# A change to a kernel

A Trainium2 kernel in raw Bass. Each change is traced through the code before it is run; then its result is given, and at the end why.

## The inputs

The reference program's inputs, by name, type and shape:

~~~text
x: float32 [8192, 128]
adj: float32 [8192, 8192]
L0_gnn_edge_index: int32 [2, 100]
L0_gnn_L: float32 [2, 2]
L0_gnn_mass: float32 [8192]
L0_gnn_evals0: float32 [64]
L0_gnn_evals1: float32 [128]
L0_gnn_diffusion_time: float32 [2, 128]
L1_gnn_Wq: float32 [128, 128]
L1_gnn_bq: float32 [128]
L1_gnn_Wk: float32 [128, 128]
L1_gnn_bk: float32 [128]
L1_gnn_Wv: float32 [128, 128]
L1_gnn_bv: float32 [128]
L1_gnn_Ws: float32 [128, 128]
L1_gnn_bs: float32 [128]
L1_gnn_Wb: float32 [384, 1]
~~~

## The kernel

This version passes the check below. Parts that the changes do not touch are left out, as marked.

~~~python
from contextlib import ExitStack
import numpy as np
import concourse.bass as bass
from concourse import mybir
F32 = mybir.dt.float32
BF16 = mybir.dt.bfloat16
U32 = mybir.dt.uint32
I32 = mybir.dt.int32
ALU = mybir.AluOpType
ACT = mybir.ActivationFunctionType
AX_X = mybir.AxisListType.X
P = 128
N = 8192
C = 128
T = N // P
V0, V1 = 64, 128
H, HC = 4, 32
BANK = 512
HALF = N // 2
NBUF = 4
EPS = 1e-5
SCALE = float(1.0 / np.sqrt(np.float32(HC)))
FAR = 1e30
CREDIT = 1
SEG = 1024
SEGS = HALF // SEG
NCAND = N // SEG * 8
SLOTS = [k - 1 for k, tiles in ((29, 1), (16, 1), (15, 1), (14, 2), (13, 4), (12, 4), (11, 7), (10, 8), (9, 9), (8, 9),
                            (7, 8), (6, 5), (5, 3), (4, 2)) for _ in range(tiles)]
assert len(SLOTS) == T and SLOTS == sorted(SLOTS, reverse=True)
FEWEST, NCLS = 4, 16
MOST = FEWEST + NCLS - 1
ROW = 260
YW = C + 1
AT_COL, AT_VAL, AT_ID = C, C + NCAND, C + 2 * NCAND
WIDE0 = [sum(SLOTS[:j]) + j for j in range(T + 1)]
RING = 3
WAYS_SLOTS = {ways: [sum(SLOTS[j % ways:j + 1:ways]) for j in range(T)] for ways in (2, RING)}
def runs(key):
    out = []
    for j in range(T):
        if j and key(j) == key(j - 1):
            out[-1][1] += 1
        else:
            out.append([j, 1])
    return out
def for_tiles(eng, body, ways, step=None, per=None, after=None):
    if ways == 2:
        parts = runs(lambda j: (SLOTS[j], SLOTS[min(j + 2, T - 1)], j >= T - 2, j < 4))
# ... lines 50 to 66 left out
class Steps:
    def __init__(self, eng, sem, carrier=None):
        self.eng, self.sem, self.base, self.turn, self.k, self.carrier = eng, sem, 0, None, 0, carrier
    def __call__(self, ins, carry=False):
        self.k += 1
        ins.then_inc(self.sem, 1)
        past = self.base if self.turn is None else self.turn * self.per + self.base
        self.eng.wait_ge(self.sem, past + self.k)
        if carry and self.turn is not None:
            self.eng.sem_inc(self.carrier, 1)
    def mark(self, ins):
        self.k += 1
        ins.then_inc(self.sem, 1)
        return self.k
    def need(self, place):
        past = self.base if self.turn is None else self.turn * self.per + self.base
        self.eng.wait_ge(self.sem, past + place)
    def enter(self, turn, per):
        self.base += self.k
        self.turn, self.per, self.k = turn, per, 0
    def leave(self, turns):
        assert self.k == self.per, (self.k, self.per)
        self.base += turns * self.per
        self.turn, self.k = None, 0
def build_program(nc, x, adj, mass, evals0, evals1, diff_time, Wq, bq, bq_row, Wk, bk, bk_row, Wv, bv, Ws, bs, Wb, out):
    with ExitStack() as ctx:
        def sb(name, shape, dt=F32):
            return ctx.enter_context(nc.sbuf_tensor(name, shape, dt))
        def sem(name):
            return ctx.enter_context(nc.semaphore(name))
        keep = nc.dram_tensor("kept_rows", [N, 2 * C], F32, kind="Internal").ap()
        records = nc.dram_tensor("records", [N, ROW], F32, kind="Internal").ap()
        y_table = nc.dram_tensor("y_table", [N, YW], F32, kind="Internal").ap()
        kv_table = nc.dram_tensor("kv_table", [N, 2 * C], F32, kind="Internal").ap()
        xsq_rows = nc.dram_tensor("xsq_rows", [N, 3 * C], F32, kind="Internal").ap()
        REC = T * ROW
# ... lines 103 to 105 left out
        rec = rec_all.rearrange("p (t w) -> p t w", w=ROW)
# ... lines 107 to 110 left out
        y_rows = arena[:, adj0 + N:].rearrange("p (t w) -> p t w", w=YW)
        scores = arena[:, adj0 + N:adj0 + 2 * N]
        free_at = [0]
        def carve(words):
            free_at[0] += words
            return arena[:, free_at[0] - words:free_at[0]]
        KMAX = SLOTS[0]
# ... lines 118 to 176 left out
        n_pos = sb("n_pos", [P, 2, T])
        n_neg = sb("n_neg", [P, 2, T])
        tri = sb("tri", [P, P], BF16)
        ones = sb("ones", [P, P], BF16)
        cls = sb("cls", [P, NCLS])
        limit = sb("limit", [P, NCLS])
        degree = sb("degree", [P, T])
        clipped = sb("clipped", [P, T])
        rank = sb("rank", [P, T])
        rank_u = sb("rank_u", [P, T], U32)
        bad = sb("bad", [P, 8])
# ... lines 188 to 207 left out
        diag = sb("diag", [P, T])
        small = sb("small", [P, 24])
        NHOT = NCLS * T
        hot = junk[1][:, 0:NHOT]
# ... lines 212 to 214 left out
        bank = [ctx.enter_context(nc.psum_tensor(f"bank{b}", [P, BANK], F32)) for b in range(8)]
# ... lines 216 to 222 left out
        y_scaled = sem("y_scaled")
        y_turned = [sem(f"y_turned{b}") for b in range(2)]
        y_copied = [sem(f"y_copied{b}") for b in range(2)]
# ... lines 226 to 257 left out
        N_CONST = 14
        N_READY = 2 * SEGS + 6 + 2 * NCLS
# ... lines 260 to 263 left out
        cand_ready = sem("cand_ready")
        cand_used = sem("cand_used")
        counted = sem("counted")
        const_ready = sem("const_ready")
        pool_step = sem("pool_step")
        hot_ready = sem("hot_ready")
        before_ready = sem("before_ready")
# ... lines 271 to 285 left out
        root_ready = sem("root_ready")
        row_ready = sem("row_ready")
        rowT_psum = sem("rowT_psum")
        rowT_ready = sem("rowT_ready")
        lin_ready = sem("lin_ready")
        lin_used = sem("lin_used")
        xsq_stored = [sem(f"xsq_stored{b}") for b in range(2)]
        kv_stored = [sem(f"kv_stored{b}") for b in range(2)]
        x_loaded = sem("x_loaded")
        y_half = sem("y_half")
        diag_loaded = sem("diag_loaded")
        own_added = sem("own_added")
        xsq_back = [sem(f"xsq_back{b}") for b in range(RING)]
        own_back = [sem(f"own_back{b}") for b in range(RING)]
        cols_back = [sem(f"cols_back{b}") for b in range(RING)]
        drawn2 = [sem(f"drawn2{b}") for b in range(RING)]
        drawn2_used = sem("drawn2_used")
        arg_ready = sem("arg_ready")
        e_ready = sem("e_ready")
# ... lines 305 to 335 left out
        def dense_pool(pool):
            with pool.Fori(0, T) as t:
                pool.wait_ge(var_ready, t + 1)
                pool.tensor_tensor(rstd[:], moments[:, 1:2], minus_half[:, 0:1], ALU.pow).then_inc(rstd_ready, 1)
            with pool.Fori(0, T) as t:
                pool.wait_ge(var2_ready, t + 1)
                pool.tensor_tensor(rstd[:], moments[:, 1:2], minus_half[:, 0:1], ALU.pow).then_inc(rstd2_ready, 1)
# ... lines 343 to 361 left out
        def dense_tensor(pe):
            with pe.Fori(0, T) as t:
                def add_group(j):
                    pe.wait_ge(turned_sbuf[j % 2], t * 8 + (j // 2 + 1) + CREDIT)
                    for i in range(4):
                        m = 4 * j + i
                        mm = pe.matmul(bank[2][:, 0:C], turned[j % 2][:, i * P:(i + 1) * P], y_rows[:, m, 0:C],
                                       start=m == 0, stop=m == T - 1)
                    mm.then_inc(turned_used[j % 2], 1)
                    return mm
                for j in range(16):
# ... lines 373 to 393 left out
            with pe.Fori(0, T) as t:
                pe.wait_ge(q_ready, t + 1)
                for h in range(H):
                    u = t * H + h
                    for j in range(16):
                        pe.wait_ge(s_masked[j % 2], u * 8 + j // 2 + CREDIT)
                        pe.matmul(bank[6 + j % 2][:], qz[:, h, :], kT[:, j * BANK:(j + 1) * BANK],
                                  start=True, stop=True).then_inc(s_psum[j % 2], 1)
                    def add_values(j):
                        pe.wait_ge(p_sbuf[j % 2], u * 8 + (j // 2 + 1) + CREDIT)
                        for i in range(4):
                            m = 4 * j + i
                            mm = pe.matmul(bank[2][:, 0:HC], turned[j % 2][:, i * P:(i + 1) * P],
                                           v_rows[:, m, h * HC:(h + 1) * HC], start=m == 0, stop=m == T - 1)
                        mm.then_inc(p_used[j % 2], 1)
                        return mm
                    pe.wait_ge(exp_ready, u + 1)
# ... lines 411 to 422 left out
        def dense_vector(dve, step):
            def normalise(src, dst, asked, given, count):
                step(dve.reduce_sum(moments[:, 0:1], src, AX_X))
                step(dve.tensor_scalar(moments[:, 0:1], moments[:, 0:1], 1.0 / C, None, ALU.mult))
                step(dve.tensor_scalar(centred[:], src, moments[:, 0:1], None, ALU.subtract))
                step(dve.scalar_tensor_tensor(out=squares[:], in0=centred[:], scalar=1.0, in1=centred[:],
                                              op0=ALU.mult, op1=ALU.mult, accum_out=moments[:, 1:2]))
                dve.tensor_scalar(moments[:, 1:2], moments[:, 1:2], 1.0 / C, EPS, ALU.mult, ALU.add).then_inc(asked, 1)
                dve.wait_ge(given, count)
                return dve.tensor_scalar(dst, centred[:], rstd[:], None, ALU.mult)
            with dve.Fori(0, T) as t:
# ... lines 434 to 446 left out
                dve.tensor_tensor(v_rows[:, t, :], bank[5][:, 2 * P:3 * P], b_all[:, 3 * C:], ALU.add)
                dve.tensor_tensor(kept[:, C:], bank[5][:, 3 * P:], b_all[:, 0:C], ALU.add).then_inc(kept_ready, 1)
                step.leave(T)
            for h in range(H):
                last = dve.memset(qz[:, h, :], 0.0)
            step(last)
            with dve.Fori(0, T) as t:
# ... lines 454 to 462 left out
                for h in range(H):
# ... lines 464 to 466 left out
                    for j in range(16):
                        dve.wait_ge(s_psum[j % 2], u * 8 + (j // 2 + 1))
                        dve.scalar_tensor_tensor(
                            out=scores[:, j * BANK:(j + 1) * BANK], in0=bank[6 + j % 2][:], scalar=SCALE,
                            in1=adj_buf[j // 8][:, (j % 8) * BANK:(j % 8 + 1) * BANK],
                            op0=ALU.mult, op1=ALU.add).then_inc(s_masked[j % 2], 1)
                    dve.wait_ge(s_masked[0], u * 8 + 8 + CREDIT)
                    dve.wait_ge(s_masked[1], u * 8 + 8 + CREDIT)
# ... lines 475 to 488 left out
                    dve.tensor_scalar(cat[:, 0:C].rearrange("p (c h) -> p h c", h=H)[:, h, :], bank[2][:, 0:HC],
                                      inv[:, h:h + 1], None, ALU.mult).then_inc(head_used, 1)
                dve.wait_ge(head_used, t * H + H + CREDIT)
                dve.wait_ge(kept_back, t * 16 + 16)
                dve.tensor_copy(cat[:, C:2 * C], kept_in[:, C:])
                step(dve.tensor_tensor(cat[:, 2 * C:], cat[:, 0:C], kept_in[:, C:], ALU.subtract))
                step(dve.tensor_tensor(prod[:], cat[:], Wb_rows[:], ALU.mult))
                dve.reduce_sum(beta[:, 0:1], prod[:], AX_X).then_inc(logit_ready, 1)
                dve.wait_ge(beta_ready, t + 1)
                step(dve.tensor_scalar(beta[:, 2:3], beta[:, 1:2], 1.0, None, ALU.add))
# ... lines 499 to 505 left out
        def at(first, turn, ways=2):
            return first + ways * turn
        def stored(first, turn, ways=2):
            return 16 * (first // ways) + 16 * turn
        def gathered(first, turn, ways):
            return 16 * SLOTS[first] * turn + 16 * WAYS_SLOTS[ways][first]
        def own_and_slots(first, turn, ways):
            return bass.ds(WIDE0[first] + ways * (SLOTS[first] + 1) * turn, SLOTS[first] + 1)
        def slots_of(first, turn, ways):
            return bass.ds(WIDE0[first] + 1 + ways * (SLOTS[first] + 1) * turn, SLOTS[first])
        def carry(eng, carrier, turn):
            if not isinstance(turn, int):
                eng.sem_inc(carrier, 1)
        def closed(tiles):
            return tiles - 3
        def sparse_sync(sp):
            sp.wait_ge(sorted_out, 16 * T)
            with sp.Fori(0, T) as t:
                sp.dma_start(rec[:, t, :], records[bass.ds(t * P, P), :]).then_inc(record_back, 16)
                sp.wait_ge(record_back, t * 16 + 16)
                carry(sp, carried_sp, t)
            def load_cols(first, turn):
                b, t = first % RING, at(first, turn, RING)
                if first >= RING:
                    sp.wait_ge(drawn2_used, t - (RING - 1))
                carry(sp, carried_sp, turn)
                sp.dma_start(draw2_cols[b][:, 0:SLOTS[first]], cols_all[:, slots_of(first, turn, RING)])\
                  .then_inc(cols_back[b], 16)
            def load(first, turn):
                if first >= RING:
                    load_cols(first, turn)
                b, t = first % RING, at(first, turn, RING)
                sp.dma_start(drawn_kv[b][:, 0:2 * C], kv_table[bass.ds(t * P, P), :]).then_inc(own_back[b], 16)
# ... lines 539 to 546 left out
        def gather(pool, table, cols, s, to, done):
            pool.indirect_dma_start(out=to, out_offset=None, in_=table,
                                    in_offset=bass.IndirectOffsetOnAxis(ap=cols[:, s:s + 1], axis=0)).then_inc(done, 16)
        def scatter(pool, table, ids, of, done):
            pool.indirect_dma_start(out=table, out_offset=bass.IndirectOffsetOnAxis(ap=ids, axis=0), in_=of,
                                    in_offset=None).then_inc(done, 16)
        def sparse_pool(pool):
            pool.wait_ge(rank_ready, 1)
# ... lines 555 to 558 left out
            def draw(first, turn):
                p = first % 2
                pool.wait_ge(draw_ready, at(first, turn) + 1)
                if first >= 2:
                    pool.wait_ge(drawn_used, at(first, turn) - 1)
                carry(pool, carried_pool, turn)
                for s in range(SLOTS[first]):
                    gather(pool, y_table, draw_cols[p], s, drawn_y[p][:, s * YW:(s + 1) * YW], drawn[p])
# ... lines 567 to 569 left out
            def draw2(first, turn):
                b = first % RING
                pool.wait_ge(cols_back[b], stored(first, turn, RING) + 16)
                carry(pool, carried_pool, turn)
                for s in range(SLOTS[first]):
                    gather(pool, kv_table, draw2_cols[b], s, drawn_kv[b][:, (s + 1) * 2 * C:(s + 2) * 2 * C], drawn2[b])
            def store_out(last, now):
                for t in range(last, now):
                    scatter(pool, out, id_all[:, t:t + 1], summed[:, t, :], final_stored)
            batches = [0]
            def power(now):
                last = batches[-1]
                pool.wait_ge(blended, now)
                inv_root, shifted = inv_root_all[:, last:now], minus_mean_all[:, last:now]
                pool.tensor_tensor(inv_root, mean_var_all[:, last:now, 1], minus_half[:, last:now], ALU.pow)\
                    .then_inc(scale_step, 1)
                n = 2 * len(batches)
                pool.wait_ge(scale_step, n - 1)
                pool.tensor_tensor(shifted, mean_var_all[:, last:now, 0], inv_root, ALU.mult).then_inc(scale_step, 1)
                pool.wait_ge(scale_step, n)
                pool.tensor_scalar(shifted, shifted, -1.0, None, ALU.mult).then_inc(power_ready, 1)
                batches.append(now)
            def close_batch(tiles):
                if closed(tiles) > batches[-1]:
                    if len(batches) > 1:
                        pool.wait_ge(final_ready, len(batches) - 1)
                        store_out(batches[-2], batches[-1])
                    power(closed(tiles))
# ... lines 598 to 604 left out
            def store_xsq(first, turn):
                p, t = first % 2, at(first, turn)
                act.wait_ge(lin_used, t + 1)
                rows = bass.ds(t * P, P)
                act.dma_start(kv_table[rows, :], xsqkv[p][:, 3 * C:]).then_inc(kv_stored[p], 16)
                act.dma_start(xsq_rows[rows, :], xsqkv[p][:, 0:3 * C]).then_inc(xsq_stored[p], 16)
            def layer0(first, turn):
                t = at(first, turn)
                act.wait_ge(mean_ready, t + 1)
                act.activation(root[:], mom[:, 1:2], ACT.Sqrt, bias=eps_col[:]).then_inc(root_ready, 1)
                act.wait_ge(rowT_psum, t + 1)
                act.activation(x1T[:], bank[4][:, 0:P], ACT.Copy).then_inc(rowT_ready, 1)
                if first >= 1:
                    store_xsq(first - 1, turn)
            for_tiles(act, layer0, 2)
            store_xsq(T - 1, 0)
            def exp_z(first, turn):
                act.wait_ge(z_ready, at(first, turn, RING) + 1)
                act.activation(small[:, 20:21], small[:, 16:17], ACT.Exp, scale=-1.0).then_inc(ez_ready, 1)
            def load_rows(first, turn):
                b, t = first % RING, at(first, turn, RING)
                act.dma_start(rows_in[b][:, C:], xsq_rows[bass.ds(t * P, P), :]).then_inc(xsq_back[b], 16)
            def layer1(first, turn):
                if first >= 1:
                    exp_z(first - 1, turn)
                act.wait_ge(arg_ready, at(first, turn, RING) + 1)
                e = logits[:, 0:(SLOTS[first] + 1) * H]
                act.activation(e, e, ACT.Exp).then_inc(e_ready, 1)
                if first + 1 < T:
                    load_rows(first + 1, turn)
# ... lines 635 to 638 left out
            def finish(tiles):
                if tiles > batches[-1]:
                    act.wait_ge(power_ready, len(batches))
                    for t in range(batches[-1], tiles):
                        last = act.activation(summed[:, t, :], summed[:, t, :], ACT.Identity,
                                              scale=inv_root_all[:, t:t + 1], bias=minus_mean_all[:, t:t + 1])
                    last.then_inc(final_ready, 1)
                    batches.append(tiles)
# ... lines 647 to 649 left out
        def sparse_tensor(pe):
            def layer0(first, turn):
                p, t = first % 2, at(first, turn)
                pe.wait_ge(drawn_used, t + 1)
                for s in range(SLOTS[first]):
                    pe.matmul(bank[p][:, 0:C], ident[:], y_prod[p][:, s * C:(s + 1) * C], start=s == 0, stop=False)
                pe.matmul(bank[p][:, 0:C], ident[:], rec[:, t, 0:C], start=False, stop=True).then_inc(pre_ready, 1)
                if first >= 1:
                    linear(first - 1, turn)
            def linear(first, turn):
                p, t = first % 2, at(first, turn)
                pe.wait_ge(row_ready, t + 1)
                pe.transpose(bank[4][:, 0:P], xsqkv[p][:, 2 * C:3 * C], ident[:]).then_inc(rowT_psum, 1)
                pe.wait_ge(rowT_ready, t + 1)
                pe.matmul(bank[6 + p][:], x1T[:], W_all[:], start=True, stop=True).then_inc(lin_ready, 1)
            for_tiles(pe, layer0, 2)
            linear(T - 1, 0)
            def layer1(first, turn):
                b = first % RING
                pe.wait_ge(drawn2_used, at(first, turn, RING) + 1)
                for s in range(SLOTS[first] + 1):
                    mm = pe.matmul(bank[b][:, 0:C], ident[:], ev_prod[b][:, s * C:(s + 1) * C], start=s == 0,
                                   stop=s == SLOTS[first])
                mm.then_inc(att_ready, 1)
            for_tiles(pe, layer1, RING)
        def sparse_vector(dve):
            step = Steps(dve, fast_step, carried)
            def wide(ap, n):
                return ap.unsqueeze(2).to_broadcast([P, ap.shape[1], n])
            def over(ap, n):
                return ap.unsqueeze(1).to_broadcast([P, n, ap.shape[1]])
# ... lines 681 to 699 left out
            def look_up(first, turn):
                p, t, K = first % 2, at(first, turn), SLOTS[first]
                same = match[:, 0:K * NCAND].rearrange("p (s c) -> p s c", c=NCAND)
                at_slots = slots_of(first, turn, 2)
                dve.tensor_scalar(lower_all[:, at_slots], top[:, 0:K], 0.0, -FAR, ALU.is_equal, ALU.mult)
                dve.tensor_copy(id_all[:, bass.ds(t, 1)], rec[:, t, AT_ID:AT_ID + 1])
                step(dve.tensor_tensor(same, wide(top[:, 0:K], NCAND), over(codes[0][:], K), ALU.is_equal))
                step(dve.tensor_tensor(same, same, over(rec[:, t, AT_VAL:AT_VAL + NCAND], K), ALU.mult))
                dve.tensor_reduce(weight[p][:, 0:K], same, AX_X, ALU.add)
            def weigh_y(first, turn):
                p, t, K = first % 2, at(first, turn), SLOTS[first]
                dve.wait_ge(drawn[p], gathered(first, turn, 2))
                rows = drawn_y[p][:, 0:K * YW].rearrange("p (s w) -> p s w", w=YW)
                dve.tensor_copy(cols_all[:, slots_of(first, turn, 2)], rows[:, :, C])
                dve.tensor_tensor(y_prod[p][:, 0:K * C].rearrange("p (s c) -> p s c", c=C), rows[:, :, 0:C],
                                  wide(weight[p][:, 0:K], C), ALU.mult).then_inc(drawn_used, 1)
            def measure(first, turn):
                dve.wait_ge(pre_ready, at(first, turn) + 1)
                carry(dve, carried, turn)
                step(dve.bn_stats(stats[:], bank[first % 2][:, 0:C]), True)
                dve.bn_aggr(mom[:], stats[:]).then_inc(mean_ready, 1)
            def take_lin(first, turn):
                p, t = first % 2, at(first, turn)
                dve.wait_ge(lin_ready, t + 1)
                if first >= 2:
                    dve.wait_ge(kv_stored[p], stored(first, turn))
                dve.tensor_tensor(xsqkv[p].rearrange("p (a c) -> p a c", c=C)[:, 0:2, :],
                                  bank[6 + p][:, 0:2 * C].rearrange("p (a c) -> p a c", c=C),
                                  b_all[:, 0:2 * C].rearrange("p (a c) -> p a c", c=C), ALU.add)
                dve.tensor_tensor(xsqkv[p][:, 3 * C:], bank[6 + p][:, 2 * C:], b_all[:, 2 * C:], ALU.add)\
                   .then_inc(lin_used, 1)
            def normalise_x1(first, turn):
                p, t = first % 2, at(first, turn)
                dve.wait_ge(root_ready, t + 1)
                if first >= 2:
                    dve.wait_ge(xsq_stored[p], stored(first, turn))
                step(dve.reciprocal(rstd[:], root[:]))
                dve.tensor_scalar(xsqkv[p][:, 2 * C:3 * C], bank[p][:, 0:C], mom[:, 0:1], rstd[:], ALU.subtract, ALU.mult)\
                   .then_inc(row_ready, 1)
            def layer0(first, turn):
                weigh_y(first, turn)
                if first >= 1:
                    measure(first - 1, turn)
                if first + 2 < T:
                    choose(first + 2, turn)
                if first >= 1:
                    normalise_x1(first - 1, turn)
                if first >= 2:
                    take_lin(first - 2, turn)
                if first + 2 < T:
                    look_up(first + 2, turn)
            for t in range(T):
                dve.scalar_tensor_tensor(out=rec[:, t, 0:C], in0=y_rows[:, t, 0:C], scalar=diag[:, t:t + 1],
                                         in1=rec[:, t, 0:C], op0=ALU.mult, op1=ALU.add).then_inc(own_added, 1)
            dve.wait_ge(y_stored, 16 * 4)
            dve.wait_ge(own_added, T)
# ... lines 756 to 764 left out
            def layer1(first, turn):
# ... lines 766 to 810 left out
                dve.tensor_tensor(
                    ev_prod[b][:, 0:K * C].rearrange("p (s h c) -> p s h c", h=H, c=HC),
                    kv[:, :, C:].rearrange("p s (h c) -> p s h c", c=HC),
                    lg3.unsqueeze(3).to_broadcast([P, K, H, HC]), ALU.mult).then_inc(drawn2_used, 1)
                total = step.mark(dve.tensor_reduce(small[:, 4:8], lgT, AX_X, ALU.add))
                if blended_now:
# ... lines 817 to 822 left out
            def add_one(t):
                dve.wait_ge(ez_ready, t + 1)
                return step.mark(dve.tensor_scalar(small[:, 21:22], small[:, 20:21], 1.0, None, ALU.add))
            def invert():
                return step.mark(dve.reciprocal(small[:, 22:23], small[:, 21:22]))
            def scale_out(first, turn):
                b, t = first % RING, at(first, turn, RING)
                dve.wait_ge(inv_ready, t + 1)
                dve.wait_ge(att_ready, t + 1)
                return step.mark(dve.tensor_tensor(rows_in[b][:, 0:C].rearrange("p (c h) -> p h c", h=H),
                                                   bank[b][:, 0:C].rearrange("p (h c) -> p h c", h=H),
                                                   wide(small[:, 12:16], HC), ALU.mult))
            def take_off(first):
                rows = rows_in[first % RING]
                return step.mark(dve.tensor_tensor(rows[:, 2 * C:3 * C], rows[:, 0:C], rows[:, C:2 * C], ALU.subtract))
            def sum_z(first):
                dve.scalar_tensor_tensor(out=cat[:], in0=rows_in[first % RING][:, 0:3 * C], scalar=1.0, in1=Wb_rows[:],
                                         op0=ALU.mult, op1=ALU.mult, accum_out=small[:, 16:17]).then_inc(z_ready, 1)
            def mix(first):
                rows = rows_in[first % RING]
                return step.mark(dve.scalar_tensor_tensor(out=att, in0=rows[:, 2 * C:3 * C], scalar=small[:, 22:23],
                                                          in1=rows[:, 0:C], op0=ALU.mult, op1=ALU.subtract))
            def add_x1(first, turn):
                b = first % RING
                return step.mark(dve.tensor_tensor(summed[:, at(first, turn, RING), :], rows_in[b][:, 3 * C:], att,
                                                   ALU.subtract))
            def measure_out(first, turn):
                carry(dve, carried, turn)
                return step.mark(dve.bn_stats(stats[:], summed[:, at(first, turn, RING), :]))
            def aggregate(first, turn):
                carry(dve, carried, turn)
                dve.bn_aggr(mean_var[first % RING][:], stats[:]).then_inc(aggregated, 1)
            def add_eps(first, turn):
                t = at(first, turn, RING)
                dve.wait_ge(aggregated, t + 1)
                dve.tensor_tensor(mean_var_all[:, t, :], mean_var[first % RING][:], eps_pair[:], ALU.add)\
                   .then_inc(blended, 1)
            def close(gate, blend):
                if gate is not None:
                    step.need(scale_out(gate, 0))
                    step.need(take_off(gate))
                step.need(add_one(blend))
                if gate is not None:
                    sum_z(gate)
                step.need(invert())
# ... lines 868 to 873 left out
            close(T - 1, T - 2)
            close(None, T - 1)
        block = ctx.enter_context(nc.Block())
        @block.sync
        def _(sp):
            def load_block(h, g, b):
                rows = bass.ds((g * NBUF + b) * P, P)
                sp.dma_start(adj_buf[b], adj[rows, h * HALF:(h + 1) * HALF]).then_inc(adj_landed[b], 16)
            load_block(0, 0, 0)
            sp.dma_start(mass_sb[:], mass).then_inc(x_loaded, 16)
            sp.dma_start(rec[:, :, 0:C], x.rearrange("(t p) c -> p t c", p=P)).then_inc(x_loaded, 16)
            load_block(0, 0, 1)
            for to, of in (
                (time_col[:], diff_time),
                (ev0[:], evals0.partition_broadcast(P)),
                (ev1[:], evals1.partition_broadcast(P)),
                (W_all[:, 0:C], Ws), (W_all[:, C:2 * C], Wq), (W_all[:, 2 * C:3 * C], Wk), (W_all[:, 3 * C:], Wv),
                (b_all[:, 0:C], bs.partition_broadcast(P)), (b_all[:, C:2 * C], bq_row.partition_broadcast(P)),
                (b_all[:, 2 * C:3 * C], bk_row.partition_broadcast(P)), (b_all[:, 3 * C:], bv.partition_broadcast(P)),
                (bq_col[:], bq), (bk_col[:], bk),
                (Wb_rows[:], Wb.rearrange("c a -> (a c)").partition_broadcast(P)),
            ):
                sp.dma_start(to, of).then_inc(loaded, 16)
            for b in range(2, NBUF):
                load_block(0, 0, b)
            sp.dma_start(diag[:], adj.rearrange("a b -> (a b)")[0:N * N:N + 1].rearrange("(t p) -> p t", p=P),
                         allow_slow_non_contiguous=True).then_inc(diag_loaded, 16)
            for h in range(2):
                with sp.Fori(1 - h, T // NBUF) as g:
                    for b in range(NBUF):
                        past = h * T + g * NBUF + (b + 1 - NBUF)
                        sp.wait_ge(adj_summed, past)
                        sp.wait_ge(cand_ready, past)
                        sp.wait_ge(counted, past)
                        load_block(h, g, b)
            sp.wait_ge(y_copied[0], 8)
            sp.wait_ge(y_copied[1], 8)
            sp.wait_ge(rank_ready, 1)
            for part in range(4):
                tiles = slice(part * T // 4, (part + 1) * T // 4)
                sp.dma_start(y_table[part * N // 4:(part + 1) * N // 4, :].rearrange("(t p) c -> p t c", p=P),
                             y_rows[:, tiles, :]).then_inc(y_stored, 16)
            sp.wait_ge(flag_ready, 1)
            dense = sp.value_load(flag[0:1, 0:1], min_val=0, max_val=1)
# ... lines 918 to 922 left out
        def _(pool):
# ... lines 924 to 932 left out
            for h in range(2):
                for k in range(SEGS):
                    pool.memset(seg_start[h][:, 8 * k:8 * k + 8], float(h * HALF + k * SEG + 1)).then_inc(const_ready, 1)
            pool.memset(ones[:], 1.0).then_inc(const_ready, 1)
            pool.memset(no_rows[:], 0.0).then_inc(const_ready, 1)
            pool.memset(eps_col[:], EPS).then_inc(const_ready, 1)
            pool.memset(eps_pair[:, 0:1], 0.0).then_inc(const_ready, 1)
            pool.memset(eps_pair[:, 1:2], EPS).then_inc(const_ready, 1)
            step(pool.memset(tri[:], 1.0))
            pool.affine_select(out=tri[:], in_=tri[:], compare_op=ALU.is_gt, fill=0.0, base=0,
                               pattern=[[1, P]], channel_multiplier=-1).then_inc(const_ready, 1)
            for k in range(NCLS):
                pool.memset(cls[:, k:k + 1], float(MOST - k)).then_inc(const_ready, 1)
                fit = sum(n + 1 >= (MOST - k if k else SLOTS[0] + 1) for n in SLOTS) if k < NCLS - 1 else T
                pool.memset(limit[:, k:k + 1], float(fit * P)).then_inc(const_ready, 1)
            step(pool.iota(iota_i[:], [[P, T]], base=0, channel_multiplier=1))
            step(pool.tensor_copy(rec[:, :, AT_ID:AT_ID + 1].rearrange("p t a -> p (t a)"), iota_i[:]))
            step(pool.tensor_scalar(iota_i[:], iota_i[:], 1, None, ALU.add))
            step(pool.tensor_copy(rec[:, :, AT_ID + 1:AT_ID + 2].rearrange("p t a -> p (t a)"), iota_i[:]))
            step(pool.memset(rec[:, :, AT_ID + 2:ROW], 0.0))
            pool.wait_ge(const_ready, N_READY)
            def file(h, g, b):
                t = g * NBUF + b
                pool.wait_ge(cand_ready, g * NBUF + (h * T + b + 1))
                pool.sem_inc(carried_pool, 1)
                at = h * SEGS * 8
                step(pool.tensor_copy(cand_float[:], cand_col[b][:]))
                step(pool.tensor_tensor(rec[:, t, AT_COL + at:AT_COL + at + SEGS * 8], cand_float[:], seg_start[h][:],
                                        ALU.add))
                pool.tensor_copy(rec[:, t, AT_VAL + at:AT_VAL + at + SEGS * 8], cand_val[b][:]).then_inc(cand_used, 1)
            for h in range(2):
                if h:
                    half_y = yT[:, 0:HALF].rearrange("p (t v) -> p t v", v=V1)
                    pool.wait_ge(y_scaled, 8)
                    pool.tensor_tensor(half_y, half_y, decay1[:].unsqueeze(1).to_broadcast([P, T // 2, V1]), ALU.mult)\
                        .then_inc(y_half, 1)
# ... lines 969 to 980 left out
        def _(act):
            def weigh(g, b):
                t = g * NBUF + b
                act.activation(xm[b][:], rec[:, t, 0:C], ACT.Copy, scale=mass_sb[:, bass.ds(t, 1)])\
                   .then_inc(xm_ready, 1)
            def count(h, g, b):
                t = g * NBUF + b
                act.wait_ge(adj_landed[b], g * 16 + 16 * (h * (T // NBUF) + 1))
                done = g * NBUF + (h * T + b)
                if h or b or not isinstance(g, int):
                    act.wait_ge(counted, done)
                act.activation(junk[0], adj_buf[b], ACT.Sign, accum_out=n_pos[:, h, bass.ds(t, 1)])
                act.activation(junk[1], adj_buf[b], ACT.Relu, scale=-1.0, accum_out=n_neg[:, h, bass.ds(t, 1)])\
                   .then_inc(counted, 1)
            act.wait_ge(x_loaded, 32)
            for b in range(NBUF):
                weigh(0, b)
            for b in range(NBUF):
                count(0, 0, b)
            act.wait_ge(loaded, 16 * N_CONST)
            act.activation(neg_time[:], time_col[:], ACT.Copy, scale=-1.0).then_inc(neg_ready, 1)
            act.wait_ge(neg_ready, 1)
            act.activation(decay0[:], ev0[:], ACT.Exp, scale=neg_time[:, 0:1]).then_inc(decay_ready, 1)
            act.activation(decay1[:], ev1[:], ACT.Exp, scale=neg_time[:, 1:2]).then_inc(decay_ready, 1)
            act.wait_ge(decay_ready, 2)
            for h in range(2):
                if h:
                    act.wait_ge(adj_summed, T)
                    for t in range(T // 2):
                        scaled = act.activation(yT[:, t * P:(t + 1) * P], bank[t // 4][:, t % 4 * P:(t % 4 + 1) * P],
                                                ACT.Copy, scale=decay0[:, t:t + 1])
                        if t % 4 == 3:
                            scaled.then_inc(y_scaled, 1)
                with act.Fori(1 - h, T // NBUF) as g:
                    for b in range(NBUF):
                        act.wait_ge(adj_summed, h * T + g * NBUF + (b + 1 - NBUF))
                        weigh(g, b)
                        count(h, g, b)
            for j in (*range(8), *range(9, 16, 2)):
                act.wait_ge(y_turned[j % 2], j // 2 + 1)
                act.activation(y_rows[:, 4 * j:4 * j + 4, 0:C], bank[j % 2][:].rearrange("p (t c) -> p t c", c=C),
                               ACT.Copy).then_inc(y_copied[j % 2], 1)
            act.wait_ge(cand_used, 2 * T)
            act.wait_ge(counted, 2 * T)
            act.activation(junk[0].rearrange("p (t c) -> p t c", c=NCAND), rec[:, :, AT_VAL:AT_VAL + NCAND],
                           ACT.Sign, accum_out=bad[:, 0:1]).then_inc(candidates_counted, 1)
            act.wait_ge(flag_ready, 1)
            dense = act.value_load(flag[0:1, 0:1], min_val=0, max_val=1)
# ... lines 1029 to 1033 left out
        def _(pe):
            def add_block(h, g, b, first, last):
                pe.wait_ge(adj_landed[b], g * 16 + 16 * (h * (T // NBUF) + 1))
                pe.wait_ge(xm_ready, g * NBUF + (h * T + b + 1))
                for k in range(8):
                    if h and first:
                        pe.wait_ge(y_scaled, k + 1)
                    mm = pe.matmul(bank[k][:], xm[b][:], adj_buf[b][:, k * BANK:(k + 1) * BANK],
                                   start=first, stop=last)
                mm.then_inc(adj_summed, 1)
            for h in range(2):
                for b in range(NBUF):
                    add_block(h, 0, b, b == 0, False)
                with pe.Fori(1, T // NBUF - 1) as g:
                    for b in range(NBUF):
                        add_block(h, g, b, False, False)
                for b in range(NBUF):
                    add_block(h, T // NBUF - 1, b, False, b == NBUF - 1)
            pe.wait_ge(y_half, 1)
            pe.wait_ge(ident_ready, 3)
            for j in range(16):
                if j < 2:
                    pe.wait_ge(y_scaled, 8 + j + 1)
                elif j >= 8:
                    pe.wait_ge(y_scaled, j + 1)
                if j >= 2:
                    pe.wait_ge(y_copied[j % 2], j // 2)
                for i in range(4):
                    tp = pe.transpose(bank[j % 2][:, i * P:(i + 1) * P], yT[:, (4 * j + i) * P:(4 * j + i + 1) * P],
                                      ident[:])
                tp.then_inc(y_turned[j % 2], 1)
            for p in range(2):
                pe.wait_ge(y_copied[p], 8)
            pe.wait_ge(const_ready, N_READY)
            pe.wait_ge(hot_ready, 1)
            for k in range(NCLS * T // BANK):
                pe.matmul(bank[2 + k][:], tri[:], hot[:, k * BANK:(k + 1) * BANK], start=True, stop=True)
            for k in range(NCLS * T // BANK):
                mm = pe.matmul(bank[4 + k][:], ones[:], hot[:, k * BANK:(k + 1) * BANK], start=True, stop=True)
            mm.then_inc(before_ready, 1)
            pe.wait_ge(bad_ready, 1)
            pe.matmul(bank[6][0:1, 0:1], bad_bf[:], ones[:, 0:1], start=True, stop=True).then_inc(bad_psum, 1)
            pe.wait_ge(flag_ready, 1)
            dense = pe.value_load(flag[0:1, 0:1], min_val=0, max_val=1)
            with pe.If(dense):
                dense_tensor(pe)
            with pe.Else():
                sparse_tensor(pe)
        @block.vector
        def _(dve):
            step = Steps(dve, dve_step)
            def find(h, g, b):
                done = g * NBUF + (h * T + b)
                dve.wait_ge(adj_landed[b], g * 16 + 16 * (h * (T // NBUF) + 1))
                if h or not isinstance(g, int):
                    dve.wait_ge(cand_used, done - (NBUF - 1))
                if not isinstance(g, int):
                    dve.sem_inc(carried, 1)
                for k in range(SEGS):
                    last = dve.max(cand_val[b][:, 8 * k:8 * k + 8], adj_buf[b][:, k * SEG:(k + 1) * SEG])
                last.then_inc(cand_max, 1)
                dve.wait_ge(cand_max, done + 1)
                if not isinstance(g, int):
                    dve.sem_inc(carried, 1)
                for k in range(SEGS):
                    last = dve.max_index(cand_col[b][:, 8 * k:8 * k + 8], cand_val[b][:, 8 * k:8 * k + 8],
                                         adj_buf[b][:, k * SEG:(k + 1) * SEG])
                last.then_inc(cand_ready, 1)
            for h in range(2):
                if h == 0:
                    for b in range(NBUF):
                        find(0, 0, b)
                with dve.Fori(1 - h, T // NBUF) as g:
                    for b in range(NBUF):
                        find(h, g, b)
            dve.wait_ge(decay_ready, 2)
            dve.wait_ge(adj_summed, 2 * T)
            for t in range(T // 2, T):
                b, i = (t - T // 2) // 4, t % 4
                scaled = dve.scalar_tensor_tensor(
                    out=yT[:, t * P:(t + 1) * P], in0=bank[b][:, i * P:(i + 1) * P],
                    scalar=decay0[:, t:t + 1], in1=decay1[:], op0=ALU.mult, op1=ALU.mult)
                if i == 3:
                    scaled.then_inc(y_scaled, 1)
            dve.wait_ge(cand_ready, 2 * T)
            dve.wait_ge(counted, 2 * T)
            dve.wait_ge(const_ready, N_READY)
            step(dve.tensor_tensor(degree[:], n_pos[:, 0, :], n_pos[:, 1, :], ALU.add))
            step(dve.tensor_scalar(clipped[:], degree[:], float(FEWEST), float(MOST), ALU.max, ALU.min))
            dve.tensor_tensor(hot.rearrange("p (k t) -> p k t", k=NCLS), clipped[:].unsqueeze(1).to_broadcast([P, NCLS, T]),
                              cls[:].unsqueeze(2).to_broadcast([P, NCLS, T]), ALU.is_equal).then_inc(hot_ready, 1)
            for j in range(8, 16, 2):
                dve.wait_ge(y_turned[0], j // 2 + 1)
                dve.tensor_copy(y_rows[:, 4 * j:4 * j + 4, 0:C], bank[0][:].rearrange("p (t c) -> p t c", c=C))\
                   .then_inc(y_copied[0], 1)
            dve.wait_ge(before_ready, 1)
            dve.wait_ge(hot_ready, 1)
            NB = NCLS * T // BANK
            for k in range(NB):
                step(dve.tensor_tensor_scan(up[:, k * BANK:(k + 1) * BANK], bank[4 + k][:], no_rows[:],
                                            0.0 if k == 0 else up[:, k * BANK - 1:k * BANK], ALU.add, ALU.add))
            for k in range(NB):
                cut = slice(k * BANK, (k + 1) * BANK)
                last = dve.tensor_tensor(place[:, cut], up[:, cut], bank[4 + k][:], ALU.subtract)
            step(last)
            for k in range(NB):
                cut = slice(k * BANK, (k + 1) * BANK)
                last = dve.tensor_tensor(place[:, cut], place[:, cut], bank[2 + k][:], ALU.add)
            step(last)
            step(dve.tensor_tensor(place, place, hot, ALU.mult))
            step(dve.tensor_reduce(rank[:], place.rearrange("p (k t) -> p t k", k=NCLS), AX_X, ALU.add))
            dve.tensor_copy(y_rows[:, :, C], rank[:])
            dve.tensor_copy(rank_u[:], rank[:]).then_inc(rank_ready, 1)
            step(dve.tensor_tensor(bad_cls[:], up.rearrange("p (k t) -> p k t", k=NCLS)[:, :, T - 1], limit[:], ALU.is_gt))
            step(dve.reduce_sum(bad[:, 1:2], bad_cls[:], AX_X))
            step(dve.reduce_sum(bad[:, 2:3], degree[:], AX_X))
            dve.wait_ge(candidates_counted, 1)
            step(dve.tensor_tensor(bad[:, 3:4], bad[:, 2:3], bad[:, 0:1], ALU.not_equal))
            step(dve.tensor_reduce(bad[:, 4:5], n_neg[:], mybir.AxisListType.XY, ALU.max))
            step(dve.tensor_scalar(bad[:, 4:5], bad[:, 4:5], 0.0, None, ALU.not_equal))
            step(dve.reduce_max(bad[:, 5:6], degree[:], AX_X))
            step(dve.tensor_scalar(bad[:, 5:6], bad[:, 5:6], float(SLOTS[0] + 1), None, ALU.is_gt))
            step(dve.tensor_tensor(bad[:, 3:4], bad[:, 3:4], bad[:, 1:2], ALU.add))
            dve.wait_ge(diag_loaded, 16)
            step(dve.tensor_reduce(bad[:, 6:7], diag[:], AX_X, ALU.min))
            step(dve.tensor_scalar(bad[:, 6:7], bad[:, 6:7], 0.0, None, ALU.is_le))
            step(dve.reduce_sum(bad_sum[:], bad[:, 3:7], AX_X))
            dve.tensor_copy(bad_bf[:], bad_sum[:]).then_inc(bad_ready, 1)
            dve.wait_ge(bad_psum, 1)
            dve.tensor_scalar(flag[:], bank[6][0:1, 0:1], 0.0, None, ALU.is_gt).then_inc(flag_ready, 1)
            dve.wait_ge(flag_ready, 1)
            dense = dve.value_load(flag[0:1, 0:1], min_val=0, max_val=1)
            with dve.If(dense):
                dense_vector(dve, step)
            with dve.Else():
                sparse_vector(dve)
_INS = ["x", "adj", "L0_gnn_mass", "L0_gnn_evals0", "L0_gnn_evals1", "L0_gnn_diffusion_time",
        "L1_gnn_Wq", "L1_gnn_bq", "L1_gnn_bq_row", "L1_gnn_Wk", "L1_gnn_bk", "L1_gnn_bk_row", "L1_gnn_Wv", "L1_gnn_bv",
        "L1_gnn_Ws", "L1_gnn_bs", "L1_gnn_Wb"]
def kernel(**inputs):
    import numpy as _np
    import concourse.bacc as _bacc
    from concourse import mybir as _mybir
    from concourse.bass_utils import run_bass_kernel_spmd as _run
    nc = _bacc.Bacc("TRN2", target_bir_lowering=False, num_devices=1)
    arrays, args = {}, []
    laid_out = {"L0_gnn_mass": (T, P), "L0_gnn_diffusion_time": (2, C), "L1_gnn_bq": (1, C), "L1_gnn_bk": (1, C)}
    for name in _INS:
# ... lines 1182 to 1186 left out
        args.append(nc.dram_tensor(f"in_{name}_dram", a.shape, _mybir.dt.from_np(a.dtype), kind="ExternalInput").ap())
    args.append(nc.dram_tensor("out_dram", (N, C), F32, kind="ExternalOutput").ap())
# ... lines 1189 to 1192 left out
~~~

## The check

Each version is built for the chip and then run in the instruction-level simulator with its race detector on. The run must end, and the outputs must be finite and agree with the reference within bounds. A version can fail by a data race, a semaphore race, a deadlock, NaN or inf, wrong values, a read of memory that it has not written, or a refusal by the build. The simulator fills memory that was never written with NaN and refuses most reads of bytes that still belong to an earlier tile. The race detector takes semaphore waits and drains, with what follows from them, as order. Queue order serves between TensorE's matmuls and transposes, except in the row-tile case below; on another engine it does not order a compute instruction's write after an earlier compute instruction's read, whatever the distance. It also counts as data races, when nothing orders them, two engines on one PSUM bank and 32-partition quadrant, reads included; two matmuls from different row tiles of one tiling mode into one bank and quadrant; and two Pool instructions in which different Q7 cores both read or both write the same 16 partitions, the cores being counted from each operand's start partition. A wait on an engine's compute instruction covers its earlier compute instructions. Most reads of SBUF or PSUM bytes last written under another tensor's name are refused, padding included.

## Change 1, to the kernel above

~~~diff
--- before.py
+++ after.py
@@ -292,6 +292,7 @@
         xsq_stored = [sem(f"xsq_stored{b}") for b in range(2)]
         kv_stored = [sem(f"kv_stored{b}") for b in range(2)]
         x_loaded = sem("x_loaded")
+        x_rest_loaded = sem("x_rest_loaded")
         y_half = sem("y_half")
         diag_loaded = sem("diag_loaded")
         own_added = sem("own_added")
@@ -880,9 +881,11 @@
                 rows = bass.ds((g * NBUF + b) * P, P)
                 sp.dma_start(adj_buf[b], adj[rows, h * HALF:(h + 1) * HALF]).then_inc(adj_landed[b], 16)
             load_block(0, 0, 0)
+            x_tiles = x.rearrange("(t p) c -> p t c", p=P)
             sp.dma_start(mass_sb[:], mass).then_inc(x_loaded, 16)
-            sp.dma_start(rec[:, :, 0:C], x.rearrange("(t p) c -> p t c", p=P)).then_inc(x_loaded, 16)
-            load_block(0, 0, 1)
+            sp.dma_start(rec[:, 0:NBUF, 0:C], x_tiles[:, 0:NBUF, :]).then_inc(x_loaded, 16)
+            for b in (1, 2):
+                load_block(0, 0, b)
             for to, of in (
                 (time_col[:], diff_time),
                 (ev0[:], evals0.partition_broadcast(P)),
@@ -894,7 +897,8 @@
                 (Wb_rows[:], Wb.rearrange("c a -> (a c)").partition_broadcast(P)),
             ):
                 sp.dma_start(to, of).then_inc(loaded, 16)
-            for b in range(2, NBUF):
+            sp.dma_start(rec[:, NBUF:, 0:C], x_tiles[:, NBUF:, :]).then_inc(x_rest_loaded, 16)
+            for b in range(3, NBUF):
                 load_block(0, 0, b)
             sp.dma_start(diag[:], adj.rearrange("a b -> (a b)")[0:N * N:N + 1].rearrange("(t p) -> p t", p=P),
                          allow_slow_non_contiguous=True).then_inc(diag_loaded, 16)
@@ -1003,6 +1007,7 @@
             act.activation(decay0[:], ev0[:], ACT.Exp, scale=neg_time[:, 0:1]).then_inc(decay_ready, 1)
             act.activation(decay1[:], ev1[:], ACT.Exp, scale=neg_time[:, 1:2]).then_inc(decay_ready, 1)
             act.wait_ge(decay_ready, 2)
+            act.wait_ge(x_rest_loaded, 16)
             for h in range(2):
                 if h:
                     act.wait_ge(adj_summed, T)
@@ -1016,7 +1021,7 @@
                         act.wait_ge(adj_summed, h * T + g * NBUF + (b + 1 - NBUF))
                         weigh(g, b)
                         count(h, g, b)
-            for j in (*range(8), *range(9, 16, 2)):
+            for j in range(16):
                 act.wait_ge(y_turned[j % 2], j // 2 + 1)
                 act.activation(y_rows[:, 4 * j:4 * j + 4, 0:C], bank[j % 2][:].rearrange("p (t c) -> p t c", c=C),
                                ACT.Copy).then_inc(y_copied[j % 2], 1)
@@ -1049,6 +1054,15 @@
                         add_block(h, g, b, False, False)
                 for b in range(NBUF):
                     add_block(h, T // NBUF - 1, b, False, b == NBUF - 1)
+            def count_before():
+                pe.wait_ge(const_ready, N_READY)
+                pe.wait_ge(hot_ready, 1)
+                pe.wait_ge(y_scaled, 8 + 6)
+                for k in range(NCLS * T // BANK):
+                    pe.matmul(bank[2 + k][:], tri[:], hot[:, k * BANK:(k + 1) * BANK], start=True, stop=True)
+                for k in range(NCLS * T // BANK):
+                    mm = pe.matmul(bank[4 + k][:], ones[:], hot[:, k * BANK:(k + 1) * BANK], start=True, stop=True)
+                mm.then_inc(before_ready, 1)
             pe.wait_ge(y_half, 1)
             pe.wait_ge(ident_ready, 3)
             for j in range(16):
@@ -1056,6 +1070,8 @@
                     pe.wait_ge(y_scaled, 8 + j + 1)
                 elif j >= 8:
                     pe.wait_ge(y_scaled, j + 1)
+                if j == 8:
+                    count_before()
                 if j >= 2:
                     pe.wait_ge(y_copied[j % 2], j // 2)
                 for i in range(4):
@@ -1064,13 +1080,6 @@
                 tp.then_inc(y_turned[j % 2], 1)
             for p in range(2):
                 pe.wait_ge(y_copied[p], 8)
-            pe.wait_ge(const_ready, N_READY)
-            pe.wait_ge(hot_ready, 1)
-            for k in range(NCLS * T // BANK):
-                pe.matmul(bank[2 + k][:], tri[:], hot[:, k * BANK:(k + 1) * BANK], start=True, stop=True)
-            for k in range(NCLS * T // BANK):
-                mm = pe.matmul(bank[4 + k][:], ones[:], hot[:, k * BANK:(k + 1) * BANK], start=True, stop=True)
-            mm.then_inc(before_ready, 1)
             pe.wait_ge(bad_ready, 1)
             pe.matmul(bank[6][0:1, 0:1], bad_bf[:], ones[:, 0:1], start=True, stop=True).then_inc(bad_psum, 1)
             pe.wait_ge(flag_ready, 1)
@@ -1106,6 +1115,13 @@
                 with dve.Fori(1 - h, T // NBUF) as g:
                     for b in range(NBUF):
                         find(h, g, b)
+            dve.wait_ge(cand_ready, 2 * T)
+            dve.wait_ge(counted, 2 * T)
+            dve.wait_ge(const_ready, N_READY)
+            step(dve.tensor_tensor(degree[:], n_pos[:, 0, :], n_pos[:, 1, :], ALU.add))
+            step(dve.tensor_scalar(clipped[:], degree[:], float(FEWEST), float(MOST), ALU.max, ALU.min))
+            dve.tensor_tensor(hot.rearrange("p (k t) -> p k t", k=NCLS), clipped[:].unsqueeze(1).to_broadcast([P, NCLS, T]),
+                              cls[:].unsqueeze(2).to_broadcast([P, NCLS, T]), ALU.is_equal).then_inc(hot_ready, 1)
             dve.wait_ge(decay_ready, 2)
             dve.wait_ge(adj_summed, 2 * T)
             for t in range(T // 2, T):
@@ -1115,17 +1131,14 @@
                     scalar=decay0[:, t:t + 1], in1=decay1[:], op0=ALU.mult, op1=ALU.mult)
                 if i == 3:
                     scaled.then_inc(y_scaled, 1)
-            dve.wait_ge(cand_ready, 2 * T)
-            dve.wait_ge(counted, 2 * T)
-            dve.wait_ge(const_ready, N_READY)
-            step(dve.tensor_tensor(degree[:], n_pos[:, 0, :], n_pos[:, 1, :], ALU.add))
-            step(dve.tensor_scalar(clipped[:], degree[:], float(FEWEST), float(MOST), ALU.max, ALU.min))
-            dve.tensor_tensor(hot.rearrange("p (k t) -> p k t", k=NCLS), clipped[:].unsqueeze(1).to_broadcast([P, NCLS, T]),
-                              cls[:].unsqueeze(2).to_broadcast([P, NCLS, T]), ALU.is_equal).then_inc(hot_ready, 1)
-            for j in range(8, 16, 2):
-                dve.wait_ge(y_turned[0], j // 2 + 1)
-                dve.tensor_copy(y_rows[:, 4 * j:4 * j + 4, 0:C], bank[0][:].rearrange("p (t c) -> p t c", c=C))\
-                   .then_inc(y_copied[0], 1)
+            dve.wait_ge(diag_loaded, 16)
+            dve.reduce_sum(bad[:, 2:3], degree[:], AX_X)
+            dve.tensor_reduce(bad[:, 4:5], n_neg[:], mybir.AxisListType.XY, ALU.max)
+            dve.reduce_max(bad[:, 5:6], degree[:], AX_X)
+            step(dve.tensor_reduce(bad[:, 6:7], diag[:], AX_X, ALU.min))
+            dve.tensor_scalar(bad[:, 4:5], bad[:, 4:5], 0.0, None, ALU.not_equal)
+            dve.tensor_scalar(bad[:, 5:6], bad[:, 5:6], float(SLOTS[0] + 1), None, ALU.is_gt)
+            step(dve.tensor_scalar(bad[:, 6:7], bad[:, 6:7], 0.0, None, ALU.is_le))
             dve.wait_ge(before_ready, 1)
             dve.wait_ge(hot_ready, 1)
             NB = NCLS * T // BANK
@@ -1146,17 +1159,9 @@
             dve.tensor_copy(rank_u[:], rank[:]).then_inc(rank_ready, 1)
             step(dve.tensor_tensor(bad_cls[:], up.rearrange("p (k t) -> p k t", k=NCLS)[:, :, T - 1], limit[:], ALU.is_gt))
             step(dve.reduce_sum(bad[:, 1:2], bad_cls[:], AX_X))
-            step(dve.reduce_sum(bad[:, 2:3], degree[:], AX_X))
             dve.wait_ge(candidates_counted, 1)
             step(dve.tensor_tensor(bad[:, 3:4], bad[:, 2:3], bad[:, 0:1], ALU.not_equal))
-            step(dve.tensor_reduce(bad[:, 4:5], n_neg[:], mybir.AxisListType.XY, ALU.max))
-            step(dve.tensor_scalar(bad[:, 4:5], bad[:, 4:5], 0.0, None, ALU.not_equal))
-            step(dve.reduce_max(bad[:, 5:6], degree[:], AX_X))
-            step(dve.tensor_scalar(bad[:, 5:6], bad[:, 5:6], float(SLOTS[0] + 1), None, ALU.is_gt))
             step(dve.tensor_tensor(bad[:, 3:4], bad[:, 3:4], bad[:, 1:2], ALU.add))
-            dve.wait_ge(diag_loaded, 16)
-            step(dve.tensor_reduce(bad[:, 6:7], diag[:], AX_X, ALU.min))
-            step(dve.tensor_scalar(bad[:, 6:7], bad[:, 6:7], 0.0, None, ALU.is_le))
             step(dve.reduce_sum(bad_sum[:], bad[:, 3:7], AX_X))
             dve.tensor_copy(bad_bf[:], bad_sum[:]).then_inc(bad_ready, 1)
             dve.wait_ge(bad_psum, 1)
~~~

### Trace

1. The hunks, in order.
 - A new semaphore `x_rest_loaded`.
 - SP: the `x` load is split into `rec[:, 0:NBUF, 0:C]` on `x_loaded` and `rec[:, NBUF:, 0:C]` on `x_rest_loaded`; the blocks b=1 and 2 move ahead of the constants, and b=3 stays after.
 - ACT: a wait on `x_rest_loaded`; the copy loop now covers all j in 0..15 (banks 0 and 1, `y_rows`, `y_copied`).
 - PE: the class-count matmuls (banks 2 to 5, `hot`, `before_ready`) become `count_before()`, called at j == 8 with a new wait `y_scaled >= 14`.
 - DVE: `degree`, `clipped` and `hot` move ahead of the yT scaling; the DVE copies of bank 0 go; parts of `bad` move ahead of the `before_ready` wait.

2. The split load. ACT waits `x_loaded, 32`: mass gives 16 and the first x DMA 16, so 32 means both are whole. The four `weigh(0, b)` calls read `rec[:, t, 0:C]` for t=0..3, exactly the first slice. Do any later tiles get read early? Tile 4 is first read in `act.Fori(1 - h, ...)` at g=1, after `act.wait_ge(x_rest_loaded, 16)`; the last is t=63. The h=1 pass starts at g=0 with tile 0, also loaded. The Trainium skill's DMA page says that only the full 16 means that all data landed, and the rest has its own semaphore, so no earlier DMA can fill the count.

3. Other users of those x bytes. Pool writes columns from AT_COL=128 up, while the DMAs fill 0:128, so the bytes are disjoint. The sparse DVE update of `rec[:, t, 0:C]` lies behind `flag_ready`, and the record scatter behind `rank_ready`. Both follow DVE's `counted >= 2*T`, whose increments ACT makes after its `x_rest_loaded` wait.

4. SP issue order. The constants and the rest of x precede only b=3 and `diag`. None of these DMAs waits on compute, so ACT's new wait cannot close a cycle. `adj_landed[b]` still gets its first 16 from one load per b, then one per Fori trip.

5. DVE's early block waits `cand_ready, 2*T`, `counted, 2*T` and `const_ready, N_READY`. Can this hang now that it precedes the scaling? ACT's h=1 counts need `adj_summed`. PE's h=1 sums need `y_scaled` only from 1 to 8, which ACT produces itself after `adj_summed >= T`. None of the three waits needs a DVE scaling increment 9..16. DVE's own finds need `cand_used` from Pool, whose `y_half` step needs only `y_scaled >= 8`. No cycle.

6. `hot` in `junk[1]`. ACT's last Relu writes `junk[1]` and increments `counted`; DVE waits for 128, so the overwrite is ordered. Does the longer life of `hot` now cover a write to shared bytes? It now spans the second-half yT writes. In the passing code `hot` was written after those yT writes and before the transposes read them. An overlap would already have destroyed yT there, so the regions are disjoint. `y_rows` is disjoint by the same reasoning: its copies fell between the write of `hot` and its last read.

7. Banks at `count_before`. NCLS*T/BANK = 1024/512 = 2, so tri takes banks 2 and 3, and ones takes 4 and 5. The last readers are the DVE scalings of block b, which increment `y_scaled` to 8+b+1. Bank 5 is done at 14, and PE waits `8 + 6` = 14. ACT's first-half reads were closed by `y_scaled, k + 1` before the h=1 sums. DVE then reads banks 2 to 5 after `before_ready` while PE transposes into banks 0 and 1, so there is no shared bank. Bank 6, for the flag matmul, was last read at `y_scaled` = 15; PE waits j+1 = 15 at j=14 before it.

8. Progress through j=8. PE has done j=0..7 and waits `y_scaled >= 9`, `hot_ready` and 14. DVE reaches `hot_ready`, then scales all eight blocks; `decay_ready` and `adj_summed >= 2*T` need nothing from PE's transposes. The old DVE loop that needed `y_turned[0]` is gone, so DVE goes on to `before_ready`. PE then waits `y_copied[0] >= 4` at j=8, given by ACT's copy of j=6. At j=15 it waits `y_copied[1] >= 7`, from ACT's j=13. The totals are 8 and 8, which SP and PE expect.

9. `y_copied[0]` formerly had two incrementing engines and now has one, so no wait has rival increments. Does DVE still have order to the `y_rows` bytes it no longer writes? PE waits both counts at 8 before its bad matmul; `bad_psum`, then `flag_ready`, put every sparse DVE read after them. SP waits `y_copied` itself.

10. `before_ready` lost something: formerly it followed all transposes and copies, now only j=0..7. What does DVE write after it?
 - `y_rows[:, :, C]` is column 128, while ACT writes 0:128. The bytes beneath, if `adj_buf` shares that part of the arena, were last read before `counted`, `adj_summed` and DVE's own steps.
 - `up` and `place` are views whose base lines are left out. Overlap with `y_rows` is excluded, as that data had to survive in the passing code. Overlap with the second half of yT would be a fault and overlap with the first half would not, since PE finished those transposes before the count; no printed line shows either.

11. The moved `bad` operations. `degree` is stepped, `n_neg` is covered by `counted`, and `diag` by `diag_loaded, 16`. Columns 2, 4 and 5 are written without their own waits; is the in-place `tensor_scalar` on column 4 a stale read? The Vector page of the Trainium skill warns that the drain does not make a same-engine read safe. Here the step on column 6 comes next, and its completion wait covers the earlier DVE instructions. Columns 4 and 5 are closed in turn by the step on the last `is_le`. Column 3 is computed after `candidates_counted`, and `bad[:, 3:7]` then sums the same four values as before.

12. ACT's `junk[0]` write for the candidate count comes after `counted >= 2*T`, unchanged. It was already unordered against `up` and `place`, so they cannot share bytes with it. ACT's `y_rows` copies follow `y_scaled` 9, which now comes after DVE's `counted` wait, so ordering against ACT's own reads of `adj_buf` is only stronger.

13. Weighing. No count disagrees, and every bank and x slice has a wait. The riskiest new access is PE's write of banks 2 to 5 before the transposes end, closed by `pe.wait_ge(y_scaled, 8 + 6)`. What remains is the unseen base of `up` and `place`, and one more semaphore whose total cannot be formed. The forecast is a pass.

Verdict before the run: it passes the check (chance of passing: 81 in 100).

### Result

The version passed the check.

## Why change 1 passed

A near version failed with a semaphore race:

~~~text
SemaphoreRace: Activation (I-4339) waits for semaphore $193 x_loaded >= 32, which can be met by SP (I-53) (incremented it to 16), SP (I-54) (incremented it to 32) and also by SP (I-54) (incremented it to 32), SP (I-71) (incremented it to 48): on hardware the wait may pass after either.
~~~

From that version to this one (the hunks that bear on the fault; 2 others are left out):

~~~diff
--- before.py
+++ after.py
@@ -293,4 +293,5 @@
         kv_stored = [sem(f"kv_stored{b}") for b in range(2)]
         x_loaded = sem("x_loaded")
+        x_rest_loaded = sem("x_rest_loaded")
         y_half = sem("y_half")
         diag_loaded = sem("diag_loaded")
@@ -897,5 +898,5 @@
             ):
                 sp.dma_start(to, of).then_inc(loaded, 16)
-            sp.dma_start(rec[:, NBUF:, 0:C], x_tiles[:, NBUF:, :]).then_inc(x_loaded, 16)
+            sp.dma_start(rec[:, NBUF:, 0:C], x_tiles[:, NBUF:, :]).then_inc(x_rest_loaded, 16)
             for b in range(3, NBUF):
                 load_block(0, 0, b)
@@ -1007,5 +1008,5 @@
             act.activation(decay1[:], ev1[:], ACT.Exp, scale=neg_time[:, 1:2]).then_inc(decay_ready, 1)
             act.wait_ge(decay_ready, 2)
-            act.wait_ge(x_loaded, 3 * 16)
+            act.wait_ge(x_rest_loaded, 16)
             for h in range(2):
                 if h:
~~~

The place most easily broken is ACT's `act.wait_ge(x_loaded, 32)`, ahead of the four `weigh(0, b)` calls that read `rec[:, t, 0:C]`. In this version only the mass load and the first slice of x increment `x_loaded`, 16 each, so 32 needs both in full. The remainder increments `x_rest_loaded`, and `act.wait_ge(x_rest_loaded, 16)` stands before the first read of tile 4.

The near version put the remainder on `x_loaded` as well, with a second wait for `3 * 16`. The message names the wait for 32 as one that I-53 and I-54 can meet, but also I-54 and I-71. I-53, I-54 and I-71 are likely the mass load, the first slice and the remainder. The separate semaphore removes I-71 from that count.

The rule comes from the message: a wait must not be reachable by an increment that it did not count, unless that increment is ordered after the wait or after the increments that the wait counted. The DMA page gives the chip side: with two DMAs in flight on one semaphore, increments of the later one can fill the count before the earlier has landed. In the near version `weigh` could then read x not yet landed on a chip (not run).

The other large move, `count_before()`, is kept right by `pe.wait_ge(y_scaled, 8 + 6)`: blocks 0 to 5, hence banks 2 to 5, have been scaled by then.

The trace in hindsight. The forecast was right. Step 2 decided it, with both counts and the first reads; step 7 closed the banks.
Step 1, "the blocks b=1 and 2 move ahead of the constants": only b=2 moves; b=1 was already ahead of them.
Step 3, "whose increments ACT makes after": 4 of the 128 come before; the last 124 come after, which suffices.
Step 4, "precede only b=3 and `diag`": the Fori loads and the `y_table` stores follow too.
Step 6, "before the transposes read them": no wait ordered `hot` before transposes j=0..9; j=10 was the first, through `y_copied[0]` 5. Likewise ACT's copies j=0..7 and j=9 were not held until after `hot`.
Step 10, "now only j=0..7": true of transposes; the copies PE has waited for are j=0..5.
Steps 6 and 10 rested on unprinted bases of `hot`, `up` and `place`; the pass settles those doubts for the check, and the semaphore total.

To carry over. When one DMA is split so that a consumer can start on its first part, check that each wait's count can be reached only by the DMAs it is meant for; here the later part, ordered after neither the wait nor the DMAs that it counted, was given its own semaphore.
